# A change to a kernel

A Trainium2 kernel in raw Bass. Each change is traced through the code before it is run; then its result is given, and at the end why.

## The inputs

From the reference program:

~~~python
kernel_name = 'mk_hybrid_d1_jaxref_r8_9d45ff'
~~~

The reference program's inputs, by name, type and shape:

~~~text
L0_attn_a_x: float32 [8, 256, 128]
L0_attn_a_norm_scale: float32 [128]
L0_attn_a_in_w: float32 [128, 512]
L0_attn_a_in_b: float32 [512]
L0_attn_a_conv_w: float32 [4, 256]
L0_attn_a_conv_b: float32 [256]
L0_attn_a_xproj_w: float32 [256, 96]
L0_attn_a_dt_w: float32 [64, 256]
L0_attn_a_dt_b: float32 [256]
L0_attn_a_A_log: float32 [256, 16]
L0_attn_a_D: float32 [256]
L0_attn_a_out_w: float32 [256, 128]
L0_attn_a_out_b: float32 [128]
L0_attn_b_W_uv: float32 [128, 640]
L0_attn_b_b_uv: float32 [640]
L0_attn_b_gamma: float32 [2, 128]
L0_attn_b_beta: float32 [2, 128]
L0_attn_b_W_out: float32 [256, 128]
L0_attn_b_b_out: float32 [128]
L0_ffn_router_w: float32 [128, 8]
L0_ffn_w_gate: float32 [8, 128, 352]
L0_ffn_w_up: float32 [8, 128, 352]
L0_ffn_w_down: float32 [8, 352, 128]
~~~

## The kernel

This version passes the check below. Parts that the changes do not touch are left out, as marked.

~~~python
from contextlib import ExitStack
import concourse.bass as bass
from concourse import mybir
ALU = mybir.AluOpType
ACT = mybir.ActivationFunctionType
AX = mybir.AxisListType
F32 = mybir.dt.float32
F32R = mybir.dt.float32r
I32 = mybir.dt.int32
U32 = mybir.dt.uint32
P = 128
H = 128
T = 256
S = 8
NC = T // P
IT = 2
NS = 16
KC = 4
PAD = KC - 1
RK = 64
XP = 128
NE = 8
# ... lines 23 to 29 stand in the diff
NST = 3
NCH = 3
CH = 4
EPS = 1e-5
# ... lines 34 to 52 stand in the diff
M_SOFT = {"m_abs": 8.49, "m_e": 9.47, "m_u": 12.22, "m_ln": 13.89, "m_w": 11.07, "m_w2": 10.1, "m_delta": 18.79}
M_GATE = {"m_pg": -0.98, "m_g": 1.6}
M_OUT = {"m_gate": 1.35, "m_out": 2.01, "m_res": 5.3}
NORM = {"n_stats": 0.14, "n_pow": -0.13, "n_nb": 1.51, "n_norm": 2.3, "n_turn": 3.73, "n_hi": 3.74, "n_lo": 4.28}
ROUTE = {"r_logits": 0.11, "r_top": 0.87, "r_index": 1.07, "r_th": 1.31, "r_w2": 2.03, "r_spread": 2.56,
         "r_weight": 3.04}
ATTEND = {"a_pb": 0, "a_b": -0.24, "a_qk": 1.48, "a_pu": 0.46, "a_u": 2.6, "a_sc": 3.34, "a_rl": 2.88, "a_sq": 3.16,
# ... lines 60 to 70 stand in the diff
    plan = []
    def put(at, table, arg, stretch=1.0):
        for name, lag in table.items():
            plan.append((at + lag * stretch, name, arg))
    for q, (s, which) in enumerate(QUEUE):
        at = start_of(s, which)
        put(at + AT["norm"], NORM, ("q", q))
# ... lines 78 to 114 stand in the diff
        def sb(name, shape, dt=F32):
            return ctx.enter_context(nc.sbuf_tensor(name, shape, dt))
        def two(bank):
            return bank.rearrange("p (a t) -> p a t", a=2)
        ps = ctx.enter_context(nc.psum_tensor("ps", [P, 8, 512], F32))
        s = {n: ctx.enter_context(nc.semaphore(n)) for n in SEMS}
        bc = nc.dram_tensor("bc", (S, 2 * NS * T), F32).ap()
# ... lines 122 to 128 stand in the diff
        iota8 = sb("iota8", [P, NE])
        vec = sb("vec", [P, V_END])
        qvec = sb("qvec", [P, 2])
        cw_sum = sb("cw_sum", [P, IT])
        bias2 = sb("bias2", [P, IT])
        A = sb("A", [P, IT, NS])
# ... lines 135 to 137 left out
        inw_hi = sb("inw_hi", [P, (KC + 1) * IT * P], F32R)
        inw_lo = sb("inw_lo", [P, (KC + 1) * IT * P], F32R)
# ... lines 140 to 146 stand in the diff
        up_lo = sb("up_lo", [P, FW], F32R)
# ... lines 148 to 156 stand in the diff
        X = sb("X", [P, S, NC, H])
        m_bn = sb("m_bn", [P, NC, 6])
# ... lines 159 to 163 left out
        m_xhi = sb("m_xhi", [P, T + PAD + 1], F32R)
        m_xlo = sb("m_xlo", [P, T + PAD + 1], F32R)
        h = sb("h", [P, IT, T])
        gact = sb("gact", [P, IT, T])
        xe = sb("xe", [P, T])
        sp_e = sb("sp_e", [P, IT, T])
        sp_u = sb("sp_u", [P, IT, T])
        sp_ln = sb("sp_ln", [P, IT, T])
        delta = sb("delta", [P, IT, T])
        rows_ring = sb("rows_ring", [P, NCH * CH * 2 * T])
        rowsbc = rows_ring[:].rearrange("p (r n k t) -> p r n k t", r=NCH, n=CH, k=2)
        dA = sb("dA", [P, NDA, IT, T])
        st = sb("st", [P, NST, IT, T])
        yacc = sb("yacc", [P, 2, IT, T])
# ... lines 178 to 183 left out
        xhi = {k: sb(f"xhi_{k}", [P, T], F32R) for k in (0, 1, "A")}
        xlo = {k: sb(f"xlo_{k}", [P, T], F32R) for k in (0, 1, "A")}
# ... lines 186 to 191 left out
        spread_w = sb("spread_w", [P, NC, 2, NE])
        wts = sb("wts", [P, 2, NC, NE])
# ... lines 194 to 216 stand in the diff
                    share[name](arg)
        block = ctx.enter_context(nc.Block())
        @block.sync
        def _(sp):
            def setup(_):
                def seq(k, n):
                    return x[k * T:(k + n) * T, :].rearrange("(s c p) h -> p (s c) h", c=NC, p=P)
# ... lines 224 to 243 stand in the diff
                    sp.dma_start(down[0:rows, :, k, :],
                                 down_w[:, k * P:k * P + rows, :].rearrange("e p h -> p e h")).then_inc(s["d_down"], 16)
            def bc_out(u):
                sp.wait_ge(s["m_xe"], u + 1)
                sp.dma_start(bc[u].rearrange("(r t) -> r t", t=T), xe[96:128, :]).then_inc(s["d_bc"], 16)
            def rows(arg):
                u, c = arg
                g = u * (NS // CH) + c
# ... lines 252 to 269 stand in the diff
        def _(pool):
            def setup(_):
                nc.gpsimd.memset(ident[:], 0.0).then_inc(s["w_zero"], 1)
                pool.wait_ge(s["w_zero"], 1)
# ... lines 274 to 277 left out
                nc.gpsimd.memset(one_at[:], 0.0).then_inc(s["w_zero"], 1)
                nc.gpsimd.iota(iota_i[:], pattern=[[1, NE]], base=0, channel_multiplier=0).then_inc(s["w_iota"], 1)
                pool.wait_ge(s["w_zero"], 4)
                nc.gpsimd.affine_select(out=msk[:], in_=msk[:], compare_op=ALU.is_ge, fill=0.0, base=PAD - 1,
# ... lines 282 to 288 stand in the diff
            def n_pow(arg):
                l = norms[arg]
# ... lines 291 to 294 left out
            def m_w2(u):
                pool.wait_ge(s["m_w"], u + 1)
                nc.gpsimd.tensor_tensor(sp_e[:], sp_e[:], sp_ln[:], ALU.subtract).then_inc(s["m_w2"], 1)
            def mulC(arg):
                u, n = arg
                i = u * NS + n
                pool.wait_ge(s["m_scan"], i + 1)
                row = rowsbc[:, (i // CH) % NCH, n % CH, 1:2, :].broadcast_to([P, IT, T])
                nc.gpsimd.tensor_tensor(st[:, i % NST], st[:, i % NST], row, ALU.mult).then_inc(s["m_p"], 1)
# ... lines 304 to 317 stand in the diff
                          "sum": sum_states, "m_gate": m_gate})
        @block.scalar
        def _(act):
# ... lines 321 to 325 left out
                    loaded[0] = name
            def setup(_):
# ... lines 328 to 335 stand in the diff
            def split_gate(_):
                float32r_part("d_gate", gate_raw, gate_hi)
            def split_uv(_):
                float32r_part("d_uv", uv_raw, uv_hi)
                float32r_part("d_rw", rw_raw[:], rw_hi)
            def split_up(_):
# ... lines 342 to 350 left out
            def m_hi(u):
                act.wait_ge(s["m_xt"], u + 1)
# ... lines 353 to 359 stand in the diff
                act.wait_ge(s["m_ph"], u + 1)
                if u:
                    act.wait_ge(s["m_dx"], u)
                    act.wait_ge(s["m_y0"], u)
# ... lines 364 to 409 left out
            def decay(arg):
                u, n = arg
                i = u * NS + n
                table("exp")
# ... lines 414 to 420 stand in the diff
                    ins = nc.scalar.activation(dA[:, i % NDA, it, 1:], delta[:, it, 1:], ACT.Exp, scale=A[:, it, n:n + 1])
                ins.then_inc(s["m_dA"], 1)
            def n_norm(arg):
# ... lines 424 to 453 left out
            def silu(arg):
                q, j = arg
                k = q * NP + j
                table("silu")
# ... lines 458 to 464 stand in the diff
                nc.scalar.activation(at_base[:], chainps[:, 0:T], ACT.Silu, bias=v(V_UVB + 2)).then_inc(s["a_b"], 1)
            def a_qk(a):
                act.wait_ge(s["a_b"], a + 1)
# ... lines 468 to 488 left out
            def a_rl(a):
                act.wait_ge(s["a_sc"], a + 1)
                if a:
                    act.wait_ge(s["a_av"], a)
                nc.scalar.activation(at_s[:], two(chainps), ACT.Relu).then_inc(s["a_rl"], 1)
# ... lines 494 to 500 stand in the diff
                          "a_v": a_v, "a_rl": a_rl, "a_sq": a_sq})
        @block.vector
        def _(dve):
            chain = [0]
            def mark(ins):
                chain[0] += 1
                ins.then_inc(s["v_chain"], 1)
                return chain[0]
# ... lines 509 to 527 stand in the diff
                dve.wait_ge(s["d_vecs"], 16)
                mark(nc.vector.tensor_reduce(cw_sum[:], v(V_CW, IT * KC).rearrange("p (a k) -> p a k", a=IT), AX.X, ALU.add))
                link()
# ... lines 531 to 543 stand in the diff
            def split_gate(_):
                remainder(1, gate_lo, gate_raw, gate_hi)
            def split_uv(_):
                remainder(2, uv_lo, uv_raw, uv_hi)
                remainder(3, rw_lo, rw_raw[:], rw_hi)
            def split_up(_):
# ... lines 550 to 574 left out
            def m_w(u):
                dve.wait_ge(s["m_ln"], u + 1)
                nc.vector.scalar_tensor_tensor(out=sp_ln[:], in0=sp_u[:], scalar=-1.0, in1=sp_ln[:], op0=ALU.add,
                                               op1=ALU.subtract).then_inc(s["m_w"], 1)
            def m_delta(u):
# ... lines 580 to 586 stand in the diff
                if u:
                    dve.wait_ge(s["m_dbx"], u * NS)
                nc.vector.tensor_tensor(dxps, delta[:], h[:], ALU.mult).then_inc(s["m_dx"], 1)
            def dbx(arg):
# ... lines 591 to 598 left out
                nc.vector.tensor_tensor(dbxps, dxps, row, ALU.mult).then_inc(s["m_dbx"], 1)
            def scan(arg):
                u, n = arg
                i = u * NS + n
# ... lines 603 to 613 stand in the diff
            def n_stats(arg):
# ... lines 615 to 667 left out
            def inner_step(arg):
                q, j = arg
                k = q * NP + j
# ... lines 671 to 678 stand in the diff
                dve.wait_ge(s["f_dn"], NE * q + e + 1)
                if e == 0:
                    dve.wait_ge(s["r_w"], q + 1)
                for c in range(NC):
# ... lines 683 to 689 stand in the diff
                dve.wait_ge(s["a_av"], a + 1)
                dve.wait_ge(s["a_u"], a + 1)
                nc.vector.tensor_tensor(at_u[:], at_u[:], two(chainps), ALU.mult).then_inc(s["a_ua"], 1)
# ... lines 693 to 699 stand in the diff
                          "inner": inner_step, "combine": combine, "a_ua": a_ua, "a_x": a_x})
        @block.tensor
        def _(pe):
            reader = {"chain": None, "mamba": None}
            def free(bank):
                if reader[bank]:
                    sem, value = reader[bank]
# ... lines 707 to 711 left out
            def three(bank, w, xv, start=True, stop=True):
                nc.tensor.matmul(bank, w[0], xv[0], start=start, stop=False)
                nc.tensor.matmul(bank, w[0], xv[1], start=False, stop=False)
                return nc.tensor.matmul(bank, w[1], xv[0], start=False, stop=stop)
# ... lines 716 to 722 left out
            def m_ph(u):
# ... lines 724 to 728 left out
                for it in range(IT):
                    for k in range(KC):
                        cols = slice((k * IT + it) * P, (k * IT + it + 1) * P)
# ... lines 732 to 734 left out
                                           start=False, stop=True)
# ... lines 736 to 741 stand in the diff
                    ins = three(two(mambaps)[:, it], (inw_hi[:, cols], inw_lo[:, cols]),
                                (m_xhi[:, PAD:PAD + T], m_xlo[:, PAD:PAD + T]))
                ins.then_inc(s["m_pg"], 1)
                reader["mamba"] = ("m_g", u + 1)
            def m_xp(u):
# ... lines 747 to 753 left out
            def m_dt(u):
# ... lines 755 to 760 left out
                ins.then_inc(s["m_dt"], 1)
                reader["mamba"] = ("m_delta", u + 1)
# ... lines 763 to 775 stand in the diff
                ins.then_inc(s["m_out"], 1)
                reader["mamba"] = ("m_x1", u + 1)
            def n_turn(arg):
# ... lines 779 to 783 left out
            def r_logits(q):
# ... lines 785 to 787 left out
                for c in range(NC):
                    cols = slice(c * P, (c + 1) * P)
                    ins = three(chainps[:, T + c * NE:T + (c + 1) * NE], (xhi[q % 2][:, cols], xlo[q % 2][:, cols]),
# ... lines 791 to 841 stand in the diff
                return xhi["A"], xlo["A"]
            def a_pb(a):
# ... lines 844 to 849 left out
            def a_pu(a):
                free("chain")
                for k in range(2):
                    cols = slice(k * P, (k + 1) * P)
                    ins = three(two(chainps)[:, k], (uv_hi[:, cols], uv_lo[:, cols]), (xa()[0][:], xa()[1][:]))
                ins.then_inc(s["a_pu"], 1)
                reader["chain"] = ("a_u", a + 1)
# ... lines 857 to 867 stand in the diff
                reader["chain"] = ("a_v", a + 1)
            def a_sc(a):
# ... lines 870 to 875 left out
            def a_av(a):
# ... lines 877 to 882 left out
                ins.then_inc(s["a_av"], 1)
                reader["chain"] = ("a_ua", a + 1)
            def a_wo(a):
# ... lines 886 to 900 stand in the diff
    import numpy as np
# ... lines 902 to 906 left out
    def cols(vector):
        return vector.reshape(-1, P).T
    conv_w = w[a + "conv_w"].reshape(KC, IT, P).transpose(2, 1, 0).reshape(P, IT * KC)
    a_log = w[a + "A_log"].reshape(IT, P, NS).transpose(1, 0, 2).reshape(P, IT * NS)
    uv_b = w[b + "b_uv"]
    vecs = np.concatenate([
# ... lines 913 to 916 left out
    xproj_w = np.zeros((P, IT, XP), np.float32)
# ... lines 918 to 923 stand in the diff
        "in_w": w[a + "in_w"],
        "conv_w": w[a + "conv_w"],
        "in_b": w[a + "in_b"][0:IT * P],
# ... lines 927 to 940 stand in the diff
    arrays, args = {}, []
    for name, array in laid.items():
        arrays[name] = np.ascontiguousarray(array)
        args.append(nc.dram_tensor(name, array.shape, mybir.dt.from_np(array.dtype), kind="ExternalInput").ap())
# ... lines 945 to 948 left out
~~~

## The check

Each version is built for the chip and then run in the instruction-level simulator with its race detector on. The run must end, and the outputs must be finite and agree with the reference within bounds. A version can fail by a data race, a semaphore race, a deadlock, NaN or inf, wrong values, a read of memory that it has not written, or a refusal by the build. The simulator fills memory that was never written with NaN and refuses most reads of bytes that still belong to an earlier tile.

## Change 1, to the kernel above

~~~diff
--- before.py
+++ after.py
@@ -23,7 +23,14 @@
 FI = 352
 NB = -(-FI // P)
 FW = NE * FI
-NP = NE * NB // 2
+GROUP = 4
+REM = FI - 2 * P
+NREM = NE // GROUP * (GROUP - 1)
+RP = NREM // 2
+NP = RP + NE
+FILLS = 2 * NP + NE
+NSUM = 1
+ROWS = 33
 COMB = NE * NC
 NR = 4
 NDA = 12
@@ -34,19 +41,16 @@
 RMS_EPS = 1e-6
 V_NS, V_INB, V_CW, V_CB, V_ALOG, V_D, V_UVB, V_GAMMA, V_BETA, V_END = 0, 1, 5, 13, 15, 47, 49, 52, 54, 56
 SEMS = """
- d_vecs d_x0 d_xs d_inw d_cwb d_cw4 d_inb4 d_xpw d_dtw d_outw d_ob d_gate d_up d_down d_uv d_vb d_wo d_wb d_rw
+ d_mv0 d_mv1 d_vecs d_x0 d_xs d_inw d_cwb d_cw4 d_inb4 d_xpw d_dtw d_outw d_rowb d_gate d_up d_down d_uv d_wo d_rw
  d_bc d_r0 d_r1 d_r2 d_out
- w_zero w_const w_iota w_msk w_psum w_A w_cwk w_inhi w_inlo w_corr w_bias w_q w_hi w_lo v_chain
+ w_zero w_const w_iota w_msk w_edge w_A w_cwk w_inhi w_inlo w_corr w_bias w_q w_bhi w_blo w_hi w_lo v_chain
  m_var m_rstd m_nb m_xm m_xt m_hi m_lo m_ph m_h m_xp m_xe m_dt m_abs m_e m_u m_ln m_w m_w2 m_delta m_dx m_y0
- m_pg m_g m_dA m_dbx m_scan m_p m_yacc m_yg m_out m_x1
+ m_pg m_g m_dA m_dbx m_scan m_p m_ysum m_yacc m_yg m_out m_x1
  n_var n_rstd n_nb n_xm n_xt n_hi n_lo r_lg r_dd r_th r_w2 r_w
  f_G f_U f_sg f_in f_dn f_x
  a_pb a_b a_qk a_pu a_u a_pv a_v a_sc a_rl a_sq a_av a_ua a_wo a_x
 """.split()
-AT = {"second": 34.91, "norm": -5.23, "route": 0.65, "pair": 1.394, "down": 18.97, "expert": 1.582,
-      "attend_norm": 0.39, "attend": 7.05, "attend_stretch": 1.747, "in": -144.89, "in_stretch": 1.533,
-      "soft": -122.4, "early": -84.16, "early_step": 1.264, "late": -48.6, "late_step": 1.255, "scan": -77.06,
-      "state": 4.201, "rows": -1.54, "dx": -81.45, "y0": -82.55, "m_out": -10.95, "m_gate": -74.58, "weights": -65.51}
+AT = {'second': 34.91, 'norm': -5.23, 'route': 0.65, 'pair': 1.394, 'down': 18.97, 'expert': 1.582, 'attend_norm': 0.39, 'attend': 7.05, 'attend_stretch': 1.747, 'in': -144.89, 'in_stretch': 1.533, 'soft': -122.4, 'early': -84.16, 'early_step': 1.264, 'late': -48.6, 'late_step': 1.255, 'scan': -77.06, 'state': 4.201, 'rows': -1.54, 'dx': -4.39, 'y0': -5.49, 'm_out': -1.11, 'm_gate': 2.48, 'weights': -65.51}
 PERIOD = 70.0
 M_IN = {"m_stats": -0.84, "m_pow": 0.67, "m_nb": 0.9, "m_norm": 2.12, "m_turn": 1, "m_hi": 3.52, "m_lo": 2.64,
         "m_ph": 5.04, "m_h": 6.22, "m_xp": 8.55, "m_xe": 9.39, "bc_out": 11.18, "m_dt": 13.32}
@@ -60,11 +64,17 @@
           "a_pv": 4.67, "a_v": 5.48, "a_av": 7.06, "a_ua": 9.97, "a_wo": 9.06, "a_x": 12.09}
 PAIR = {"gate": -0.37, "up": 2.18, "silu": 0.66, "inner": 1.85}
 EXPERT = {"down": -1.16, "combine": 3.87}
+EARLY = {"f1": [0, 0, 0], "f2": [0, 0, 0, 0, 0, 0, 0, 0], "scan": [0, 0, 0], "state": [0, 0, 0], "in": [0, 0, 0], "soft": [0, 0, 0],
+         "early": [0, 0, 0], "late": [0, 0, 0], "attend": [0, 0, 0, 0, 0, 0, 0, 0]}
+TAPS = {"taps": 0.5, "gate_taps": 9}
 WEIGHTS = {"load_experts": -15.9, "split_gate": 4.57, "split_uv": 5.39, "split_up": 19.45}
 STATE = {"dbx": -2.06, "scan": 0.58, "mulC": -0.53, "sum": 1.58}
 def start_of(s, which):
     last = s == S - 1
-    return PERIOD * s if which == 1 else PERIOD * (s if last else s + 1) + AT["second"] * (2 if last else 1)
+    at = PERIOD * s if which == 1 else PERIOD * (s if last else s + 1) + AT["second"] * (2 if last else 1)
+    return at + moved("f1" if which == 1 else "f2", s)
+def moved(stage, s):
+    return EARLY[stage][s] if s < len(EARLY[stage]) else 0
 QUEUE = sorted(((s, which) for s in range(S) for which in (1, 2)), key=lambda f: start_of(*f))
 PLACE = {f: q for q, f in enumerate(QUEUE)}
 def build_plan():
@@ -78,37 +88,49 @@
         put(at + AT["route"], ROUTE, q)
         for j in range(NP):
             put(at + AT["pair"] * j, PAIR, (q, j))
+        for g in range(NE // GROUP):
+            plan.append((at + AT["pair"] * (RP + g) + PAIR["inner"] + 0.2, "move", (q, g)))
         for e in range(NE):
             put(at + AT["down"] + AT["expert"] * e, EXPERT, (q, e))
         if which == 2:
             plan.append((at + AT["second"], "store", s))
     for s in range(S):
-        f = start_of(s, 1)
-        a = start_of(s + 1, 1) if s < S - 1 else start_of(s - 1, 2)
-        put(a + AT["attend_norm"], NORM, ("a", s))
-        put(a + AT["attend"], ATTEND, s, AT["attend_stretch"])
-        put(f + AT["in"], M_IN, s, AT["in_stretch"])
-        put(f + AT["soft"], M_SOFT, s)
+        f = PERIOD * s
+        a = f + PERIOD if s < S - 1 else start_of(s - 1, 2)
+        put(a + AT["attend_norm"] + moved("attend", s), NORM, ("a", s))
+        put(a + AT["attend"] + moved("attend", s), ATTEND, s, AT["attend_stretch"])
+        put(f + AT["in"] + moved("in", s), M_IN, s, AT["in_stretch"])
+        put(f + AT["soft"] + moved("soft", s), M_SOFT, s)
+        scan = f + AT["scan"] + moved("scan", s)
+        step = AT["state"] * (1 + moved("state", s))
         for n in range(NS):
             early = n < NS // 2
             k = n if early else n - NS // 2
-            plan.append((f + (AT["early"] + AT["early_step"] * k if early else AT["late"] + AT["late_step"] * k), "decay", (s, n)))
-            put(f + AT["scan"] + AT["state"] * n, STATE, (s, n))
-        plan.append((f + AT["dx"], "m_dx", s))
-        plan.append((f + AT["y0"], "m_y0", s))
+            if early:
+                at = AT["early"] + moved("early", s) + AT["early_step"] * k
+            else:
+                at = AT["late"] + moved("late", s) + AT["late_step"] * k
+            plan.append((f + at, "decay", (s, n)))
+            put(scan + step * n, STATE, (s, n))
+        plan.append((scan + AT["dx"], "m_dx", s))
+        plan.append((scan + AT["y0"], "m_y0", s))
         for c in range(NS // CH):
-            plan.append((f + AT["scan"] + AT["state"] * (CH * c - 8) + AT["rows"], "rows", (s, c)))
-        put(f + AT["m_out"], M_OUT, s)
-        put(f + AT["m_gate"], M_GATE, s)
-    put(-200, {"setup": 0}, 0)
+            plan.append((scan + step * (CH * c - 8) + AT["rows"], "rows", (s, c)))
+        put(scan + step * NS + AT["m_out"], M_OUT, s)
+        put(scan + AT["m_gate"], M_GATE, s)
+    put(-PERIOD * 2 + AT["in"] - 60, {"setup": 0}, 0)
+    put(AT["in"] + moved("in", 0), TAPS, 0)
     put(AT["weights"], WEIGHTS, 0)
     return [(name, arg) for _, name, arg in sorted(plan, key=lambda entry: entry[0])]
 def norm_order(schedule):
     return {arg: l for l, arg in enumerate(arg for name, arg in schedule if name == "n_stats")}
-def last_pair(e):
-    return (NB * e + NB - 1) // 2
-def build(nc, x, vecs, in_w, conv_w, in_b, xproj_w, dt_w, out_w, out_b, gate_w, up_w, down_w, uv_w, v_b, wo_w, wo_b,
-          router_w, out):
+def down_tiles(e):
+    g, k = divmod(e, GROUP)
+    r = g * (GROUP - 1) + k
+    return [(RP + e, 0, P), (RP + e, 1, P), (r // 2, r % 2, REM) if k < GROUP - 1 else (None, g, REM)]
+def last_reader(j):
+    return j - RP if j >= RP else GROUP * (min(2 * j + 1, NREM - 1) // (GROUP - 1) + 1) - 1
+def build(nc, x, vecs, in_w, conv_w, in_b, xproj_w, dt_w, out_w, gate_w, up_w, down_w, uv_w, wo_w, row_b, router_w, out):
     schedule = build_plan()
     norms = norm_order(schedule)
     with ExitStack() as ctx:
@@ -122,7 +144,8 @@
         rot = [ps[:, k, :] for k in range(NR)]
         chainps, mambaps, dxps, dbxps = ps[:, 4, :], ps[:, 5, :], two(ps[:, 6, :]), two(ps[:, 7, :])
         ident = sb("ident", [P, P])
-        ones_row = sb("ones_row", [1, P])
+        ones_rows = sb("ones_rows", [ROWS, P], F32R)
+        rowb = sb("rowb", [ROWS, 4 * P], F32R)
         one_at = sb("one_at", [P, 1])
         neghalf = sb("neghalf", [P, NC])
         iota_i = sb("iota_i", [P, NE], I32)
@@ -140,7 +163,6 @@
         xpw = sb("xpw", [P, IT, XP])
         dtw = sb("dtw", [RK + 1, IT * P])
         outw = sb("outw", [P, IT, H])
-        ob_row = sb("ob_row", [1, H])
         gate_hi = sb("gate_hi", [P, FW], F32R)
         gate_lo = sb("gate_lo", [P, FW], F32R)
         up_hi = sb("up_hi", [P, FW], F32R)
@@ -148,9 +170,7 @@
         down = sb("down", [P, NE, NB, H])
         uv_hi = sb("uv_hi", [P, 640], F32R)
         uv_lo = sb("uv_lo", [P, 640], F32R)
-        vb_row = sb("vb_row", [1, 2 * P])
         wo = sb("wo", [P, 2, H])
-        wb_row = sb("wb_row", [1, H])
         rw_raw = sb("rw_raw", [P, NE])
         rw_hi = sb("rw_hi", [P, NE], F32R)
         rw_lo = sb("rw_lo", [P, NE], F32R)
@@ -194,23 +214,28 @@
         sg = sb("sg", [P, 2, 2, T])
         inner_ring = sb("inner_ring", [P, NP * 2 * T])
         inner = inner_ring[:].rearrange("p (r b t) -> p r b t", r=NP, b=2)
+        moved_rows = sb("moved_rows", [REM, NE // GROUP, T])
         at_base, at_q, at_k = sb("at_base", [P, T]), sb("at_q", [P, T]), sb("at_k", [P, T])
         at_uv = sb("at_uv", [P, 4 * T])
         at_u = at_uv[:, 0:2 * T].rearrange("p (a t) -> p a t", a=2)
         at_v = at_uv[:, 2 * T:].rearrange("p (a t) -> p a t", a=2)
         at_s = sb("at_s", [P, 2, T])
         gate_raw, up_raw = inner_ring[:, 0:FW], inner_ring[:, FW:2 * FW]
+        ob_rows, wb_rows, vb_rows = rowb[:, 0:H], rowb[:, H:2 * H], rowb[:, 2 * H:]
         uv_raw = at_uv[:, 0:640]
         cw_all, in_raw = rows_ring[:, 0:KC * IT * P], rows_ring[:, KC * IT * P:(KC + 2) * IT * P]
-        in_taps = rows_ring[:, 2048:2048 + (KC + 1) * IT * P]
+        in_taps = rows_ring[:, 2048:2048 + KC * IT * P]
+        rowb_raw = rows_ring[0:ROWS, 4096:4096 + 4 * P]
         d_row = [s["d_r0"], s["d_r1"], s["d_r2"]]
         def v(col, n=1):
             return vec[:, col:col + n]
-        def tile_cols(j, k):
-            e, n = divmod(2 * j + k, NB)
-            return e * FI + n * P, min(P, FI - n * P)
-        def combined(q, slot):
-            return COMB * (q - 1) + NC * (NE - NR + slot + 1)
+        def bank_of(q, k):
+            return rot[(q * FILLS + k) % NR]
+        def emptied(q, k):
+            q, k = divmod(q * FILLS + k - NR, FILLS)
+            if k >= 2 * NP:
+                return s["f_x"], COMB * q + NC * (k - 2 * NP + 1)
+            return s["f_in" if k % 2 else "f_sg"], q * NP + k // 2 + 1
         def run_schedule(share):
             for name, arg in schedule:
                 if name in share:
@@ -224,20 +249,20 @@
                 def tiles(k, n):
                     return X[:, k:k + n].rearrange("p s c h -> p (s c) h")
                 sp.dma_start(tiles(0, 1), seq(0, 1)).then_inc(s["d_x0"], 16)
+                sp.dma_start(cw_all, conv_w.rearrange("k i -> (k i)").partition_broadcast(P)).then_inc(s["d_cwb"], 16)
                 sp.dma_start(in_raw, in_w).then_inc(s["d_inw"], 16)
-                sp.dma_start(cw_all, conv_w.rearrange("k i -> (k i)").partition_broadcast(P)).then_inc(s["d_cwb"], 16)
                 sp.dma_start(vec[:], vecs).then_inc(s["d_vecs"], 16)
                 sp.dma_start(cw4[:], conv_w).then_inc(s["d_cw4"], 16)
                 sp.dma_start(inb4[:], in_b.partition_broadcast(KC)).then_inc(s["d_inb4"], 16)
-                for sem, dst, src in (("d_xpw", xpw[:], xproj_w), ("d_dtw", dtw[:], dt_w), ("d_outw", outw[:], out_w),
-                                      ("d_ob", ob_row[:], out_b)):
+                for sem, dst, src in (("d_xpw", xpw[:], xproj_w), ("d_dtw", dtw[:], dt_w), ("d_outw", outw[:], out_w)):
                     sp.dma_start(dst, src).then_inc(s[sem], 16)
+                for k in (0, ROWS - 1):
+                    sp.dma_start(rowb_raw[k:k + 1, :], row_b).then_inc(s["d_rowb"], 16)
                 sp.dma_start(tiles(1, S - 1), seq(1, S - 1)).then_inc(s["d_xs"], 16)
             def load_experts(_):
                 sp.dma_start(gate_raw, gate_w).then_inc(s["d_gate"], 16)
                 sp.dma_start(up_raw, up_w).then_inc(s["d_up"], 16)
-                for sem, dst, src in (("d_rw", rw_raw[:], router_w), ("d_uv", uv_raw, uv_w), ("d_vb", vb_row[:], v_b),
-                                      ("d_wo", wo[:], wo_w), ("d_wb", wb_row[:], wo_b)):
+                for sem, dst, src in (("d_rw", rw_raw[:], router_w), ("d_uv", uv_raw, uv_w), ("d_wo", wo[:], wo_w)):
                     sp.dma_start(dst, src).then_inc(s[sem], 16)
                 for k in range(NB):
                     rows = min(P, FI - k * P)
@@ -252,18 +277,28 @@
                 if c == 0:
                     sp.wait_ge(s["d_bc"], 16 * (u + 1))
                 if g < NCH:
-                    sp.wait_ge(s["w_inlo"], 1)
+                    sp.wait_ge(s["w_inlo"], 2)
+                    sp.wait_ge(s["w_blo"], 1)
                 else:
                     sp.wait_ge(s["m_p"], CH * (g - NCH + 1))
                 src = bc[u, c * CH * 2 * T:(c + 1) * CH * 2 * T].partition_broadcast(P)
                 dst = rows_ring[:, (g % NCH) * CH * 2 * T:(g % NCH + 1) * CH * 2 * T]
                 sp.dma_start(dst, src).then_inc(d_row[g % NCH], 16)
+            def move(arg):
+                q, g = arg
+                if q:
+                    sp.wait_ge(s["f_dn"], NE * (q - 1) + GROUP * (g + 1))
+                for k in range(GROUP - 1):
+                    r = g * (GROUP - 1) + k
+                    if k == 0 or r % 2 == 0:
+                        sp.wait_ge(s["f_in"], NP * q + r // 2 + 1)
+                    sp.dma_start(moved_rows[32 * k:32 * (k + 1), g, :], inner[REM:P, r // 2, r % 2, :]).then_inc(s[f"d_mv{g}"], 16)
             def store(k):
                 sp.wait_ge(s["f_x"], COMB * (PLACE[k, 2] + 1))
                 rows_out = out[k * T:(k + 1) * T, :].rearrange("(c p) h -> p c h", p=P)
                 sp.dma_start(rows_out, X[:, k]).then_inc(s["d_out"], 16)
-            run_schedule({"setup": setup, "load_experts": load_experts, "bc_out": bc_out, "rows": rows, "store": store})
-            for sem in ("d_cw4", "d_xs", "d_vb", "d_wo", "d_wb", "d_rw", "d_uv"):
+            run_schedule({"setup": setup, "load_experts": load_experts, "bc_out": bc_out, "rows": rows, "move": move, "store": store})
+            for sem in ("d_cw4", "d_xs", "d_wo", "d_rw", "d_uv"):
                 sp.wait_ge(s[sem], 16)
             sp.wait_ge(s["d_out"], 16 * S)
         @block.gpsimd
@@ -282,7 +317,6 @@
                                         pattern=[[-1, KC]], channel_multiplier=-1).then_inc(s["w_msk"], 1)
                 nc.gpsimd.affine_select(out=one_at[:], in_=one_at[:], compare_op=ALU.not_equal, fill=1.0, base=-RK,
                                         pattern=[[0, 1]], channel_multiplier=1).then_inc(s["w_msk"], 1)
-                nc.gpsimd.memset(ones_row[:], 1.0).then_inc(s["w_msk"], 1)
             def m_pow(u):
                 pool.wait_ge(s["m_var"], u + 1)
                 nc.gpsimd.tensor_tensor(m_r[:], m_ve[:], neghalf[:], ALU.pow).then_inc(s["m_rstd"], 1)
@@ -304,14 +338,18 @@
             def sum_states(arg):
                 u, n = arg
                 i = u * NS + n
+                if u < NSUM:
+                    return
                 pool.wait_ge(s["m_p"], i + 1)
                 if n == 0:
                     pool.wait_ge(s["m_y0"], u + 1)
                 else:
-                    pool.wait_ge(s["m_yacc"], i)
+                    pool.wait_ge(s["m_yacc"], i - NS * NSUM)
                 nc.gpsimd.tensor_tensor(yacc[:, u % 2], yacc[:, u % 2], st[:, i % NST], ALU.add).then_inc(s["m_yacc"], 1)
             def m_gate(u):
-                pool.wait_ge(s["m_yacc"], (u + 1) * NS)
+                if u < NSUM:
+                    return
+                pool.wait_ge(s["m_yacc"], (u + 1 - NSUM) * NS)
                 pool.wait_ge(s["m_g"], u + 1)
                 nc.gpsimd.tensor_tensor(yacc[:, u % 2], yacc[:, u % 2], gact[:], ALU.mult).then_inc(s["m_yg"], 1)
             run_schedule({"setup": setup, "m_pow": m_pow, "n_pow": n_pow, "m_w2": m_w2, "mulC": mulC,
@@ -328,8 +366,16 @@
                 table("exp")
                 act.wait_ge(s["d_vecs"], 16)
                 nc.scalar.activation(A[:].rearrange("p a n -> p (a n)"), v(V_ALOG, IT * NS), ACT.Exp).then_inc(s["w_A"], 1)
-                act.wait_ge(s["w_cwk"], 2)
-                nc.scalar.copy(inw_hi[:], in_taps).then_inc(s["w_inhi"], 1)
+            def taps(_):
+                act.wait_ge(s["w_cwk"], 1)
+                nc.scalar.copy(inw_hi[:, 0:KC * IT * P], in_taps[:, 0:KC * IT * P]).then_inc(s["w_inhi"], 1)
+            def gate_taps(_):
+                act.wait_ge(s["d_inw"], 16)
+                nc.scalar.copy(inw_hi[:, KC * IT * P:], in_raw[:, IT * P:]).then_inc(s["w_inhi"], 1)
+                act.wait_ge(s["d_rowb"], 32)
+                act.wait_ge(s["w_edge"], 1)
+                nc.scalar.copy(rowb[0:1, :], rowb_raw[0:1, :])
+                nc.scalar.copy(rowb[ROWS - 1:ROWS, :], rowb_raw[ROWS - 1:ROWS, :]).then_inc(s["w_bhi"], 1)
             def float32r_part(sem, whole, hi):
                 act.wait_ge(s[sem], 16)
                 nc.scalar.copy(hi[:], whole).then_inc(s["w_hi"], 1)
@@ -353,7 +399,7 @@
                 if u:
                     act.wait_ge(s["m_pg"], u)
                 else:
-                    act.wait_ge(s["w_psum"], 1)
+                    act.wait_ge(s["w_edge"], 1)
                 nc.scalar.activation(m_xhi[:, PAD:PAD + T], mambaps[:, 0:T], ACT.Copy, scale=v(V_NS)).then_inc(s["m_hi"], 1)
             def m_h(u):
                 table("silu")
@@ -414,7 +460,7 @@
                 act.wait_ge(s["m_delta"], u + 1)
                 if i == 0:
                     act.wait_ge(s["w_A"], 2)
-                    act.wait_ge(s["w_psum"], 1)
+                    act.wait_ge(s["w_edge"], 1)
                 if i >= NDA:
                     act.wait_ge(s["m_scan"], i - NDA + 1)
                 for it in range(IT):
@@ -458,7 +504,7 @@
                 act.wait_ge(s["f_G"], k + 1)
                 if k >= 2:
                     act.wait_ge(s["f_in"], k - 1)
-                nc.scalar.activation(sg[:, k % 2], two(rot[(2 * j) % NR]), ACT.Silu).then_inc(s["f_sg"], 1)
+                nc.scalar.activation(sg[:, k % 2], two(bank_of(q, 2 * j)), ACT.Silu).then_inc(s["f_sg"], 1)
             def a_b(a):
                 table("silu")
                 act.wait_ge(s["a_pb"], a + 1)
@@ -494,7 +540,7 @@
             def a_sq(a):
                 act.wait_ge(s["a_rl"], a + 1)
                 nc.scalar.activation(at_s[:], at_s[:], ACT.Square).then_inc(s["a_sq"], 1)
-            run_schedule({"setup": setup, "split_gate": split_gate, "split_uv": split_uv, "split_up": split_up,
+            run_schedule({"setup": setup, "taps": taps, "gate_taps": gate_taps, "split_gate": split_gate, "split_uv": split_uv, "split_up": split_up,
                           "m_norm": m_norm, "m_hi": m_hi, "m_h": m_h, "m_g": m_g, "m_xe": m_xe, "m_abs": m_abs,
                           "m_e": m_e, "m_u": m_u, "m_ln": m_ln, "m_y0": m_y0, "decay": decay, "n_norm": n_norm,
                           "n_hi": n_hi, "r_th": r_th, "r_w2": r_w2, "silu": silu, "a_b": a_b, "a_qk": a_qk, "a_u": a_u,
@@ -509,19 +555,25 @@
             def link():
                 dve.wait_ge(s["v_chain"], chain[0])
             def setup(_):
-                mark(nc.vector.memset(m_xhi[:, 0:PAD].bitcast(F32), 0.0))
-                mark(nc.vector.memset(m_xlo[:, 0:PAD].bitcast(F32), 0.0))
-                mark(nc.vector.memset(dA[:, :, :, 0:1].rearrange("p n a o -> p (n a) o"), 0.0))
-                nc.vector.memset(ps[:, 0:NR, :], 0.0).then_inc(s["w_psum"], 1)
-                dve.wait_ge(s["w_iota"], 1)
-                mark(nc.vector.tensor_copy(iota8[:], iota_i[:]))
+                mark(nc.vector.memset(ones_rows[:].bitcast(F32), 0.0))
+                nc.vector.memset(rowb[:].bitcast(F32), 0.0)
+                link()
+                for k in (0, ROWS - 1):
+                    nc.vector.memset(ones_rows[k:k + 1, :].bitcast(F32), 1.0)
+                nc.vector.memset(m_xhi[:, 0:PAD].bitcast(F32), 0.0)
+                nc.vector.memset(m_xlo[:, 0:PAD].bitcast(F32), 0.0)
+                nc.vector.memset(dA[:, :, :, 0:1].rearrange("p n a o -> p (n a) o"), 0.0).then_inc(s["w_edge"], 1)
+            def taps(_):
                 dve.wait_ge(s["d_inw"], 16)
-                nc.vector.tensor_copy(in_taps[:, KC * IT * P:], in_raw[:, IT * P:]).then_inc(s["w_cwk"], 1)
                 dve.wait_ge(s["d_cwb"], 16)
-                taps = "p (k i) -> p k i"
-                nc.vector.tensor_tensor(in_taps[:, 0:KC * IT * P].rearrange(taps, k=KC), cw_all.rearrange(taps, k=KC),
+                split = "p (k i) -> p k i"
+                conv = slice(0, KC * IT * P)
+                nc.vector.tensor_tensor(in_taps[:, conv].rearrange(split, k=KC), cw_all.rearrange(split, k=KC),
                                         in_raw[:, 0:IT * P].unsqueeze(1).broadcast_to([P, KC, IT * P]),
                                         ALU.mult).then_inc(s["w_cwk"], 1)
+                dve.wait_ge(s["w_inhi"], 1)
+                nc.vector.tensor_tensor(inw_lo[:, conv], in_taps[:, conv], inw_hi[:, conv].bitcast(F32),
+                                        ALU.subtract).then_inc(s["w_inlo"], 1)
                 dve.wait_ge(s["d_cw4"], 16)
                 dve.wait_ge(s["d_inb4"], 16)
                 nc.vector.tensor_tensor(cw4[:], cw4[:], inb4[:], ALU.mult).then_inc(s["w_corr"], 1)
@@ -531,13 +583,21 @@
                 mark(nc.vector.tensor_tensor(cw_sum[:], cw_sum[:], v(V_INB, IT), ALU.mult))
                 link()
                 nc.vector.tensor_tensor(bias2[:], cw_sum[:], v(V_CB, IT), ALU.add).then_inc(s["w_bias"], 1)
-                mark(nc.vector.tensor_scalar(qvec[:, 0:1], v(V_GAMMA), 1.0 / T, None, ALU.mult))
-                nc.vector.tensor_scalar(qvec[:, 1:2], v(V_BETA), 1.0 / T, None, ALU.mult).then_inc(s["w_q"], 1)
                 dve.wait_ge(s["w_A"], 1)
                 a = A[:].rearrange("p a n -> p (a n)")
                 nc.vector.tensor_scalar(a, a, -1.0, None, ALU.mult).then_inc(s["w_A"], 1)
-                dve.wait_ge(s["w_inhi"], 1)
-                nc.vector.tensor_tensor(inw_lo[:], in_taps, inw_hi[:].bitcast(F32), ALU.subtract).then_inc(s["w_inlo"], 1)
+            def gate_taps(_):
+                gates = slice(KC * IT * P, (KC + 1) * IT * P)
+                dve.wait_ge(s["w_inhi"], 2)
+                nc.vector.tensor_tensor(inw_lo[:, gates], in_raw[:, IT * P:], inw_hi[:, gates].bitcast(F32),
+                                        ALU.subtract).then_inc(s["w_inlo"], 1)
+                dve.wait_ge(s["w_bhi"], 1)
+                nc.vector.tensor_tensor(rowb[ROWS - 1:ROWS, :], rowb_raw[ROWS - 1:ROWS, :],
+                                        rowb[ROWS - 1:ROWS, :].bitcast(F32), ALU.subtract).then_inc(s["w_blo"], 1)
+                dve.wait_ge(s["w_iota"], 1)
+                mark(nc.vector.tensor_copy(iota8[:], iota_i[:]))
+                mark(nc.vector.tensor_scalar(qvec[:, 0:1], v(V_GAMMA), 1.0 / T, None, ALU.mult))
+                nc.vector.tensor_scalar(qvec[:, 1:2], v(V_BETA), 1.0 / T, None, ALU.mult).then_inc(s["w_q"], 1)
             def remainder(n, lo, whole, hi):
                 dve.wait_ge(s["w_hi"], n)
                 nc.vector.tensor_tensor(lo[:], whole, hi[:].bitcast(F32), ALU.subtract).then_inc(s["w_lo"], 1)
@@ -580,7 +640,7 @@
                 dve.wait_ge(s["m_w2"], u + 1)
                 if u:
                     dve.wait_ge(s["m_dA"], u * NS)
-                nc.vector.scalar_tensor_tensor(out=delta[:], in0=two(mambaps), scalar=0.0, in1=sp_e[:], op0=ALU.max,
+                nc.vector.scalar_tensor_tensor(out=delta[:], in0=two(mambaps), scalar=0.0, in1=sp_e[:], op0=ALU.min,
                                                op1=ALU.add).then_inc(s["m_delta"], 1)
             def m_dx(u):
                 dve.wait_ge(s["m_delta"], u + 1)
@@ -603,11 +663,21 @@
                 dve.wait_ge(s["m_dA"], i + 1)
                 dve.wait_ge(s["m_dbx"], i + 1)
                 if i >= NST:
-                    dve.wait_ge(s["m_yacc"], i - NST + 1)
+                    old = i - NST + 1
+                    if old <= NS * NSUM:
+                        dve.wait_ge(s["m_ysum"], old)
+                    else:
+                        dve.wait_ge(s["m_yacc"], old - NS * NSUM)
                 flat = "p a t -> p (a t)"
                 nc.vector.tensor_tensor_scan(out=st[:, i % NST].rearrange(flat), data0=dA[:, i % NDA].rearrange(flat),
                                              data1=dbxps.rearrange(flat), initial=0.0, op0=ALU.mult,
                                              op1=ALU.add).then_inc(s["m_scan"], 1)
+            def m_gate(u):
+                if u >= NSUM:
+                    return
+                dve.wait_ge(s["m_ysum"], (u + 1) * NS)
+                dve.wait_ge(s["m_g"], u + 1)
+                nc.vector.tensor_tensor(yacc[:, u % 2], two(rot[0]), gact[:], ALU.mult).then_inc(s["m_yg"], 1)
             def m_res(u):
                 dve.wait_ge(s["m_out"], u + 1)
                 nc.vector.tensor_tensor(X[:, u], X[:, u], two(mambaps[:, 0:T]), ALU.add).then_inc(s["m_x1"], 1)
@@ -671,8 +741,8 @@
                 dve.wait_ge(s["f_sg"], k + 1)
                 dve.wait_ge(s["f_U"], k + 1)
                 if q:
-                    dve.wait_ge(s["f_dn"], NE * (q - 1) + (2 * j + 1) // NB + 1)
-                nc.vector.tensor_tensor(inner[:, j], sg[:, k % 2], two(rot[(2 * j + 1) % NR]), ALU.mult).then_inc(s["f_in"], 1)
+                    dve.wait_ge(s["f_dn"], NE * (q - 1) + last_reader(j) + 1)
+                nc.vector.tensor_tensor(inner[:, j], sg[:, k % 2], two(bank_of(q, 2 * j + 1)), ALU.mult).then_inc(s["f_in"], 1)
             def combine(arg):
                 q, e = arg
                 u, _ = QUEUE[q]
@@ -683,7 +753,7 @@
                     i = COMB * q + NC * e + c
                     if e:
                         dve.wait_ge(s["f_x"], i - 1)
-                    part = rot[e % NR][:, c * H:(c + 1) * H]
+                    part = bank_of(q, 2 * NP + e)[:, c * H:(c + 1) * H]
                     nc.vector.scalar_tensor_tensor(out=X[:, u, c, :], in0=part, scalar=wts[:, q % 2, c, e:e + 1],
                                                    in1=X[:, u, c, :], op0=ALU.mult, op1=ALU.add).then_inc(s["f_x"], 1)
             def a_ua(a):
@@ -693,7 +763,7 @@
             def a_x(a):
                 dve.wait_ge(s["a_wo"], a + 1)
                 nc.vector.tensor_tensor(X[:, a], X[:, a], two(chainps[:, 0:T]), ALU.add).then_inc(s["a_x"], 1)
-            run_schedule({"setup": setup, "split_gate": split_gate, "split_uv": split_uv, "split_up": split_up,
+            run_schedule({"setup": setup, "taps": taps, "gate_taps": gate_taps, "split_gate": split_gate, "split_uv": split_uv, "split_up": split_up, "m_gate": m_gate,
                           "m_stats": m_stats, "m_nb": m_nb, "m_lo": m_lo, "m_w": m_w, "m_delta": m_delta, "m_dx": m_dx,
                           "dbx": dbx, "scan": scan, "m_res": m_res, "n_stats": n_stats, "n_nb": n_nb, "n_lo": n_lo,
                           "r_top": r_top, "r_index": r_index, "r_spread": r_spread, "r_weight": r_weight,
@@ -736,6 +806,8 @@
                 ins.then_inc(s["m_ph"], 1)
                 reader["mamba"] = ("m_h", u + 1)
             def m_pg(u):
+                if u == 0:
+                    pe.wait_ge(s["w_inlo"], 2)
                 free("mamba")
                 for it in range(IT):
                     cols = slice((KC * IT + it) * P, (KC * IT + it + 1) * P)
@@ -763,13 +835,12 @@
             def m_out(u):
                 if u == 0:
                     pe.wait_ge(s["d_outw"], 16)
-                    pe.wait_ge(s["d_ob"], 16)
-                    pe.wait_ge(s["w_msk"], 3)
+                    pe.wait_ge(s["w_blo"], 1)
                 free("mamba")
                 pe.wait_ge(s["m_yg"], u + 1)
                 for c in range(NC):
                     bank = mambaps[:, c * H:(c + 1) * H]
-                    nc.tensor.matmul(bank, ones_row[:], ob_row[:], start=True, stop=False)
+                    nc.tensor.matmul(bank, ones_rows[:], ob_rows, start=True, stop=False)
                     for it in range(IT):
                         ins = nc.tensor.matmul(bank, yacc[:, u % 2, it, c * P:(c + 1) * P], outw[:, it, :], start=False,
                                                stop=it == IT - 1)
@@ -791,51 +862,58 @@
                                 (rw_hi[:], rw_lo[:]))
                 ins.then_inc(s["r_lg"], 1)
                 reader["chain"] = ("r_dd", q + 1)
-            def products(slot, w, q, j):
+            def sum_states(arg):
+                u, n = arg
+                if u >= NSUM:
+                    return
+                i = u * NS + n
+                pe.wait_ge(s["m_p"], i + 1)
+                if n == 0:
+                    pe.wait_ge(s["m_y0"], u + 1)
+                    if u:
+                        pe.wait_ge(s["m_yg"], u)
+                    nc.tensor.matmul(two(rot[0]), ident[:], yacc[:, u % 2], start=True, stop=False)
+                nc.tensor.matmul(two(rot[0]), ident[:], st[:, i % NST], start=False, stop=n == NS - 1).then_inc(s["m_ysum"], 1)
+            def products(bank, w, q, j):
                 for k in range(2):
-                    first, width = tile_cols(j, k)
-                    cols = slice(first, first + width)
-                    ins = three(two(rot[slot])[0:width, k], (w[0][:, cols], w[1][:, cols]), (xhi[q % 2][:], xlo[q % 2][:]))
+                    t = 2 * (j - RP) + k if j >= RP else 2 * NE + 2 * j + k
+                    cols = slice(t * P, (t + 1) * P)
+                    ins = three(two(bank)[:, k], (w[0][:, cols], w[1][:, cols]), (xhi[q % 2][:], xlo[q % 2][:]))
                 return ins
             def gate(arg):
                 q, j = arg
-                k = q * NP + j
-                if j >= 2:
-                    pe.wait_ge(s["f_sg"], k - 1)
-                elif q:
-                    pe.wait_ge(s["f_x"], combined(q, 2 * j))
-                if k == 0:
+                if q * FILLS + 2 * j >= NR:
+                    sem, value = emptied(q, 2 * j)
+                    pe.wait_ge(sem, value)
+                elif j == 0:
                     pe.wait_ge(s["w_lo"], 1)
-                    pe.wait_ge(s["w_psum"], 1)
+                    pe.wait_ge(s["m_yg"], NSUM)
                 if j == 0:
                     pe.wait_ge(s["n_lo"], norms["q", q] + 1)
-                products((2 * j) % NR, (gate_hi, gate_lo), q, j).then_inc(s["f_G"], 1)
+                products(bank_of(q, 2 * j), (gate_hi, gate_lo), q, j).then_inc(s["f_G"], 1)
             def up(arg):
                 q, j = arg
-                k = q * NP + j
-                if j >= 2:
-                    pe.wait_ge(s["f_in"], k - 1)
-                elif q:
-                    pe.wait_ge(s["f_x"], combined(q, 2 * j + 1))
-                if k == 0:
+                if q * FILLS + 2 * j + 1 >= NR:
+                    sem, value = emptied(q, 2 * j + 1)
+                    pe.wait_ge(sem, value)
+                elif j == 0:
                     pe.wait_ge(s["w_lo"], 4)
-                products((2 * j + 1) % NR, (up_hi, up_lo), q, j).then_inc(s["f_U"], 1)
+                products(bank_of(q, 2 * j + 1), (up_hi, up_lo), q, j).then_inc(s["f_U"], 1)
             def lower(arg):
                 q, e = arg
                 if q == 0 and e == 0:
                     pe.wait_ge(s["d_down"], 16 * NB)
-                if e >= NR:
-                    pe.wait_ge(s["f_x"], COMB * q + NC * (e - NR + 1))
-                elif e % 2 == 0:
-                    pe.wait_ge(s["f_sg"], NP * q + NP - 1 + e // 2)
-                before = NP - 1 + e // 2 if e < NR and e % 2 else 0
-                pe.wait_ge(s["f_in"], NP * q + max(last_pair(e) + 1, before))
-                for c in range(NC):
-                    for n in range(NB):
-                        rows = min(P, FI - n * P)
-                        pair, half_pair = divmod(NB * e + n, 2)
-                        act_in = inner[0:rows, pair, half_pair, c * P:(c + 1) * P]
-                        ins = nc.tensor.matmul(rot[e % NR][:, c * H:(c + 1) * H], act_in, down[0:rows, e, n, :],
+                sem, value = emptied(q, 2 * NP + e)
+                pe.wait_ge(sem, value)
+                pe.wait_ge(s["f_in"], NP * q + RP + e + 1)
+                g, k = divmod(e, GROUP)
+                if k == GROUP - 1:
+                    pe.wait_ge(s[f"d_mv{g}"], 16 * (GROUP - 1) * (q + 1))
+                for c in range(NC):
+                    for n, (pair, half, rows) in enumerate(down_tiles(e)):
+                        cols = slice(c * P, (c + 1) * P)
+                        act_in = moved_rows[0:rows, half, cols] if pair is None else inner[0:rows, pair, half, cols]
+                        ins = nc.tensor.matmul(bank_of(q, 2 * NP + e)[:, c * H:(c + 1) * H], act_in, down[0:rows, e, n, :],
                                                start=n == 0, stop=n == NB - 1)
                 ins.then_inc(s["f_dn"], 1)
             def xa():
@@ -857,11 +935,11 @@
             def a_pv(a):
                 free("chain")
                 if a == 0:
-                    pe.wait_ge(s["d_vb"], 16)
+                    pe.wait_ge(s["w_blo"], 1)
                 for c in range(NC):
                     cols = slice(c * P, (c + 1) * P)
                     bank = two(chainps)[:, c]
-                    nc.tensor.matmul(bank, ones_row[:], vb_row[:], start=True, stop=False)
+                    nc.tensor.matmul(bank, ones_rows[:], vb_rows, start=True, stop=False)
                     ins = three(bank, (xa()[0][:, cols], xa()[1][:, cols]),
                                 (uv_hi[:, 2 * P:4 * P], uv_lo[:, 2 * P:4 * P]), start=False)
                 ins.then_inc(s["a_pv"], 1)
@@ -886,15 +964,14 @@
                 free("chain")
                 if a == 0:
                     pe.wait_ge(s["d_wo"], 16)
-                    pe.wait_ge(s["d_wb"], 16)
                 for c in range(NC):
                     bank = chainps[:, c * H:(c + 1) * H]
-                    nc.tensor.matmul(bank, ones_row[:], wb_row[:], start=True, stop=False)
+                    nc.tensor.matmul(bank, ones_rows[:], wb_rows, start=True, stop=False)
                     for k in range(2):
                         ins = nc.tensor.matmul(bank, at_u[:, k, c * P:(c + 1) * P], wo[:, k, :], start=False, stop=k == 1)
                 ins.then_inc(s["a_wo"], 1)
                 reader["chain"] = ("a_x", a + 1)
-            run_schedule({"m_turn": m_turn, "m_ph": m_ph, "m_pg": m_pg, "m_xp": m_xp, "m_dt": m_dt, "m_out": m_out,
+            run_schedule({"m_turn": m_turn, "m_ph": m_ph, "m_pg": m_pg, "m_xp": m_xp, "m_dt": m_dt, "sum": sum_states, "m_out": m_out,
                           "n_turn": n_turn, "r_logits": r_logits, "gate": gate, "up": up, "down": lower, "a_pb": a_pb,
                           "a_pu": a_pu, "a_pv": a_pv, "a_sc": a_sc, "a_av": a_av, "a_wo": a_wo})
 def kernel(**inputs):
@@ -918,6 +995,14 @@
     xproj_w[:, :, 0:RK] = xproj[:, :, 0:RK].transpose(1, 0, 2)
     xproj_w[:, :, 96:128:2] = xproj[:, :, RK:RK + NS].transpose(1, 0, 2)
     xproj_w[:, :, 97:128:2] = xproj[:, :, RK + NS:].transpose(1, 0, 2)
+    def tiles(weights):
+        w3 = weights.transpose(1, 0, 2)
+        parts = [w3[:, e, 0:2 * P] for e in range(NE)]
+        for g in range(0, NE, GROUP):
+            for k in range(GROUP - 1):
+                parts += [w3[:, g + k, 2 * P:], w3[:, g + GROUP - 1, 2 * P + 32 * k:2 * P + 32 * (k + 1)]]
+        return np.concatenate(parts, axis=1)
+    row_b = np.concatenate([w[a + "out_b"], w[b + "b_out"], uv_b[2 * P:4 * P]]).reshape(1, -1)
     laid = {
         "x": x.reshape(-1, H),
         "vecs": vecs,
@@ -927,14 +1012,12 @@
         "xproj_w": xproj_w,
         "dt_w": np.concatenate([w[a + "dt_w"], w[a + "dt_b"].reshape(1, -1)], axis=0),
         "out_w": w[a + "out_w"].reshape(IT, P, H).transpose(1, 0, 2),
-        "out_b": w[a + "out_b"].reshape(1, H),
-        "gate_w": w[f + "w_gate"].transpose(1, 0, 2).reshape(H, FW),
-        "up_w": w[f + "w_up"].transpose(1, 0, 2).reshape(H, FW),
+        "gate_w": tiles(w[f + "w_gate"]),
+        "up_w": tiles(w[f + "w_up"]),
         "down_w": w[f + "w_down"],
         "uv_w": w[b + "W_uv"],
-        "v_b": uv_b[2 * P:4 * P].reshape(1, 2 * P),
         "wo_w": w[b + "W_out"].reshape(2, P, H).transpose(1, 0, 2),
-        "wo_b": w[b + "b_out"].reshape(1, H),
+        "row_b": row_b,
         "router_w": w[f + "router_w"],
     }
     nc = bacc.Bacc("TRN2", target_bir_lowering=False, num_devices=1)
~~~

### Trace

1. Inventory in diff order.
- Constants: GROUP 4, REM 96, NREM 6, RP 3, NP 11, FILLS 30, NSUM 1, ROWS 33.
- Semaphores: `d_mv0/1`, `d_rowb`, `w_edge`, `w_bhi`, `w_blo`, `m_ysum` added; `w_psum`, `d_ob`, `d_vb`, `d_wb` removed.
- Plan: `moved`, `taps`, `gate_taps`, `move`, scan-relative placement.
- Helpers: `down_tiles`, `last_reader`, `bank_of`, `emptied`.
- Buffers: `ones_rows`, `rowb`, `moved_rows`; `in_taps` shrinks; `rowb_raw` in the rows ring.
- Sync: bias loads, `rows` waits, `move` DMAs.
- Pool: `sum_states` and `m_gate` only for u >= 1.
- ACT: hi parts in `taps` and `gate_taps`; `silu` bank from `bank_of`.
- DVE: setup memsets, `taps`, `gate_taps`, `m_delta` op0 from max to min, scan wait, `m_gate` for u = 0, inner and combine banks.
- PE: `sum_states` in rot[0], full-width products, new waits, bias matmuls over 33 rows.
- Host: `tiles`, `row_b`.

2. Weight tiling. 8 full experts give 16 tiles, then 6 remainder tiles of 96+32 columns: 22*128 = 2816 = NE*FI. `products` uses t = 2(j-3)+k for j >= 3 and 16+2j+k for j < 3, which runs 0..15 and 16..21. That is the order in `parts`. The inner ring is 11*512 = 5632 = 2*FW, so `gate_raw` and `up_raw` fit exactly.

3. Is the remainder of expert 3 rebuilt correctly? Tiles r = 0,1,2 carry its columns 256+32k in partitions 96..127. `move` puts them at `moved_rows[32*k:32*(k+1), 0]`, which is rows 0..95 in order. For g = 1 the tiles are r = 3,4,5; waits come at r = 3 (pair 1) and r = 4 (pair 2), and r = 5 shares pair 2. Each pass q posts 3*16 = 48 on `d_mv{g}` and expert 3 or 7 waits 48(q+1), the full count. The Trainium skill's DMA page says only the full count means landed; that is the value awaited.

4. Reuse of inner slots. `last_reader(0)` = 4*(1//3+1)-1 = 3; j = 1 gives 4*(3//3+1)-1 = 7; j = 2 gives 7; j = 3..10 give experts 0..7. Experts 3 and 7 wait for the moves first, so the DMA reads of partitions 96..127 end before the overwrite. The rewrite of `moved_rows` waits f_dn 8(q-1)+4(g+1).

5. Rotation of the four banks. For q = 0, k = 4: index 0, so `f_sg` 1. k = 5 gives `f_in` 1. Down e = 0 is k = 22: index 18, pair 9, `f_sg` 10. e = 4 is index 22, `f_x` 2. For q = 1, k = 0: index 26, `f_x` 2*(26-22+1) = 10, and bank 30 % 4 = 2 = 26 % 4. At q = 7, k = 29, index 235 is q 7, k 25: `f_x` 112+8 = 120, before the total of 128. Every fill waits for the previous user of its own bank.

6. Could unwritten PSUM be read now that the memset of `ps[:, 0:NR, :]` is gone? Products now write all 128 partitions of both halves, and each half is 256 columns. `silu` and inner read exactly that. The old narrow tile `[0:width]` no longer exists.

7. State sum on PE for u = 0. n = 0 writes `ident @ yacc` into rot[0] with start=True, then adds `st`; 17 matmuls, 16 increments of `m_ysum`. Scan i = 3 waits m_ysum 1, i = 18 waits 16, i = 19 has old = 17 and waits m_yacc 1. Pool at i = 17 waits m_yacc 1, and its gate for u = 1 waits 16. DVE `m_gate(0)` waits m_ysum 16 before reading the bank. The first FFN gate waits `m_yg` 1 before filling rot[0]. Planned order on PE: the last sum is near -12.5, `m_out` near -8.9, first gate near -0.4, so no queue cycle appears.

8. Rows ring. `cw_all` 0..1023, `in_raw` 1024..1535, `in_taps` 2048..3071, `rowb_raw` 4096..4607, ring 6144. The first three `rows` DMAs wait `w_inlo` 2 and `w_blo` 1, each incremented after the last reader of those bytes. DVE reads `cw_all` after `d_cwb` and writes disjoint bytes.

9. Bias rows. `ones_rows` is 0 except rows 0 and 32, with `link()` between the overlapping memsets. `rowb` is zeroed, ACT waits `w_edge` and `d_rowb` 32, copies hi to rows 0 and 32; DVE turns row 32 into the remainder after `w_bhi`. The product is 1*hi + 1*lo. The two ACT copies touch different partitions, and the FIFO queue puts the counted one last. Starts 0 and 32 are ordinary quadrant starts.

10. SBUF growth: 512+2048+2048 added against 512+512+1024+512+2048 removed (the inner ring loses one pair), net zero.

11. `m_delta` now reads `scalar=0.0 ... op0=ALU.min, op1=ALU.add`. What is in `sp_e`? `m_w` forms `sp_ln = (sp_u - 1) - sp_ln`, and `m_w2` forms `sp_e = sp_e - sp_ln`. The names `m_abs`, `m_e`, `m_u`, `m_ln` indicate e = exp(-|x|), u = 1+e, ln u; their bodies are left out, but the diff does not change them. Then sp_e = e-(u-1)+ln u = log1p(exp(-|x|)), and max(x,0) plus that is softplus(x).

12. With min, x = 1 gives 0+0.313 = 0.313 in place of 1.313. x = -1 gives -1+0.313 = -0.687 in place of 0.313. The error is |x| in size at every element.

13. Could a sign elsewhere compensate? The host still passes `dt_w` and `dt_b` unnegated, `A` is still multiplied by -1.0 once, and `decay` still uses scale=A. A negated softplus, with `dt_w` and `dt_b` negated too, would need min(x,0) minus log1p, while op1 is still add. Nothing compensates. `delta` feeds both `decay` and `m_dx`, so the scan, yacc, m_out and X of every sequence change.

14. Does it become inf? Negative delta with A < 0 gives dA > 1, and a scan over 256 steps could overflow if x is well below 0 throughout. The spread of dt inputs is not printed. With x near zero delta stays near 0.69 and positive, the states remain finite and only the values are off. Overflow is possible rather than shown.

15. Weighing. Banks, ring, moves and PE sum close by printed waits. The certain fault is the min in `m_delta`: no order or memory is disturbed, only arithmetic. The forecast is a finished run with finite but wrong outputs; overflow to inf is the second possibility, and an error below the tolerance for very small x the remote third.

Verdict before the run: it gives wrong values (chance of passing: 4 in 100).

### Result

The version produced NaN or inf.

~~~text
NonfiniteError: dt.float32@delta_set+1:[[512, 128], [1, 255]]_acted has 7734 nonfinite elements, 23.69485294117647%
~~~

## Trying a fix

Steps 11 to 14 found it: `op0=ALU.min` in `m_delta`. The message's offset 1 and 128 by 255 match `delta[:, it, 1:]` at `it` 0, and `acted` matches the `ACT.Exp` in `decay`. The 7734 of 32640 elements overflow there, before the scan step 14 suspected.

~~~diff
--- before.py
+++ after.py
@@ -641,5 +641,5 @@
                 if u:
                     dve.wait_ge(s["m_dA"], u * NS)
-                nc.vector.scalar_tensor_tensor(out=delta[:], in0=two(mambaps), scalar=0.0, in1=sp_e[:], op0=ALU.min,
+                nc.vector.scalar_tensor_tensor(out=delta[:], in0=two(mambaps), scalar=0.0, in1=sp_e[:], op0=ALU.max,
                                                op1=ALU.add).then_inc(s["m_delta"], 1)
             def m_dx(u):
~~~

With `ALU.max`, `delta` is again max(x, 0) plus `sp_e`, so it is not negative, and a negative `A` keeps each factor of `dA` at most 1. The patch adds no wait, count or space. The remaining risk is a second fault in the new bank rotation, moves or sums that the early stop hid; the trace's counts for them close, so a pass is likely. Chance of passing: 92 in 100.

The patched version passed the check.

The pass confirms that `op0=ALU.max` cures the fault; the patched version was not run on a chip. The one-word edit adds no order and gives up no overlap and no other part of the change. That `delta` is not negative rests on `sp_e`, whose earlier steps are left out, so that half of the forecast is a likely reading. No other printed place needs the same mend.

## Why change 1 failed

The rule is arithmetic from the code: one Exp of a product overflows fp32 once the exponent exceeds about 88.7, whatever follows it. Before the change, `max(x, 0) + sp_e` kept `delta` from going negative, on the reading of `sp_e` in step 11, and the negative `A` then kept the exponent at or below zero. A chip executes the same `min`, so its `delta` would be wrong too.

The trace in hindsight. Steps 11 to 13 found the faulty operand, but step 14 chose the wrong consequence. It said "a scan over 256 steps could overflow", treating overflow as something that builds up in `st`. The printed `decay` line exponentiates the product of `A` and `delta` in one instruction, and a large |A| brings the overflow about at a moderate negative delta.

Step 14 then leaned on "x near zero", a range that nothing printed supports, and step 15 carried that into its forecast of finite but wrong outputs. The inputs' magnitudes are not printed, so the overflow was not provable. Still, a decay factor that had been at most 1 and became an unbounded exp deserved more than the second place that step 15 gave it.

Step 7's "no queue cycle appears" rested on three planned times. The pass of the patched version bears it out, since that run reached its end.

The recounts in steps 2, 4 and 10 hold, and so do the waits of step 5. Its "total of 128" is only the count of `f_x` after pass 7: `QUEUE` has 2 * S = 16 entries, so `f_x` ends at 256. The pass shows no second fault behind the first.

To carry over. When a change can raise the exponent that an Exp receives, by a flipped sign or a larger size, evaluate that single exponent against about 88.7 before assuming the wrong values stay finite.
